# A change to a kernel

A Trainium2 kernel in raw Bass. Each change is traced through the code before it is run; then its result is given, and at the end why.

## The inputs

From the reference program:

~~~python
kernel_name = 'mk_recurrent_d1_jaxref_r8_4167d1'
~~~

The reference program's inputs, by name, type and shape:

~~~text
L0_attn_x: float32 [2, 1024, 128]
L0_attn_W_qkv: float32 [4, 128, 3072]
L0_attn_W_r: float32 [4, 128, 1024]
L0_attn_W_o: float32 [4, 1024, 128]
L0_attn_u: float32 [16, 64]
L0_attn_v: float32 [16, 64]
L0_attn_ln1_g: float32 [4, 128]
L0_attn_ln1_b: float32 [4, 128]
L0_attn_W_ff1: float32 [4, 128, 512]
L0_attn_b_ff1: float32 [4, 512]
L0_attn_W_ff2: float32 [4, 512, 128]
L0_attn_b_ff2: float32 [4, 128]
L0_attn_ln2_g: float32 [4, 128]
L0_attn_ln2_b: float32 [4, 128]
L0_ffn_w_router: float32 [8, 128]
L0_ffn_w_up: float32 [8, 512, 128]
L0_ffn_b_up: float32 [8, 512]
L0_ffn_w_down: float32 [8, 128, 512]
L0_ffn_b_down: float32 [8, 128]
~~~

## The kernel

This version passes the check below. Parts that the changes do not touch are left out, as marked.

~~~python
from contextlib import ExitStack
import concourse.bass as bass
from concourse import mybir
LAYERS, BATCH, SEQ, D, HEADS, DH, FF = 4, 2, 1024, 128, 16, 64, 512
EXPERTS, UP = 8, 512
PAIRS = HEADS // 2
# ... lines 7 to 16 stand in the diff
    f32r = mybir.dt.float32r
    ALU = mybir.AluOpType
    ACT = mybir.ActivationFunctionType
    AX = mybir.AxisListType.X
    SCALE = DH ** -0.5
    EPS = 1e-5
    ctx = ExitStack()
    with ctx:
        def sb(name, shape, dt=f32):
            return ctx.enter_context(nc.sbuf_tensor(name, shape, dt))
        def sem(name):
            return ctx.enter_context(nc.semaphore(name))
# ... lines 29 to 32 left out
        c_dram = nc.dram_tensor("c_scratch", [HEADS, 2, SEQ], f32).ap()
        rowsum_dram = nc.dram_tensor("rowsum_scratch", [PAIRS, 2, SEQ], f32).ap()
# ... lines 35 to 40 left out
        hT = sb("hT", [D, SEQ])
        h_hi = sb("h_hi", [D, SEQ], f32r)
        h_lo = sb("h_lo", [D, SEQ], f32r)
        big = sb("big", [128, 8 * SEQ])
# ... lines 45 to 50 left out
        q1 = sb("q1", [128, 2, 2, SEQ], f32r)
        q2 = sb("q2", [128, 2, 2, SEQ], f32r)
        k1 = sb("k1", [128, 2, 2, SEQ], f32r)
        k2 = sb("k2", [128, 2, 2, SEQ], f32r)
        qm = sb("qm", [128, 2, SEQ], f32r)
        kq_hi = sb("kq_hi", [128, 2, SEQ], f32r)
        kq_lo = sb("kq_lo", [128, 2, SEQ], f32r)
        v_slot = sb("v_slot", [128, 2, KT, 128])
# ... lines 59 to 65 stand in the diff
        rc_hi = sb("rc_hi", [128, 128], f32r)
        rc_lo = sb("rc_lo", [128, 128], f32r)
        rrow = sb("rrow", [2 * HEADS, SEQ], f32r)
# ... lines 69 to 71 left out
        rs_l = sb("rs_l", [128, 4])
# ... lines 73 to 80 stand in the diff
        lg = sb("lg", [128, 16, EXPERTS])
        w_rt = sb("w_rt", [D, EXPERTS])
        tie = sb("tie", [128, EXPERTS, EXPERTS])
        rt1 = sb("rt1", [128, 16, EXPERTS])
# ... lines 85 to 91 stand in the diff
        xT = flat_acc[:, 0:SEQ]
        yT = flat_probs[:, 0:SEQ].rearrange("p (t n) -> p t n", n=128)
        xn = big[:, 0:TOK]
        gacc = big[:, TOK:2 * TOK]
        gate_b = [big[:, TOK * (2 + i):TOK * (3 + i)] for i in range(2)]
# ... lines 97 to 104 left out
        bank = [ctx.enter_context(nc.psum_tensor(f"bank{i}", [128, HALF], f32)) for i in range(4)]
        mxp = ctx.enter_context(nc.psum_tensor("mxp", [128, 2, HALF], f32))
        pv = ctx.enter_context(nc.psum_tensor("pv", [128, HALF], f32))
        pj = ctx.enter_context(nc.psum_tensor("pj", [128, HALF], f32))
        acc_bank = [pv, pj]
        consts = sem("consts_loaded")
        ready0 = sem("constants_ready")
        seeded = sem("semaphores_seeded")
        x_in = sem("x_loaded")
        ln_t, ln_var, ln_rs, ln_y, ln_b, ln_out = (sem(s) for s in (
            "ln_transposed", "ln_variance", "ln_rstd", "ln_normalised", "ln_back", "ln_out"))
        dve_chain, act_chain = sem("dve_chain"), sem("act_chain")
        xn_out = sem("xn_stored")
        lg_done, route_ln, route_ex, route_g, route_tr, route_cp, route_out = (sem(s) for s in (
            "logits", "route_sub", "route_exp", "route_gates", "route_transposed", "route_copied", "route_stored"))
        e_in = [sem("expert_loaded0"), sem("expert_loaded1")]
# ... lines 121 to 135 stand in the diff
        add_done = [sem("sum_added0"), sem("sum_added1")]
        pv_ev, sum_mm, sum_cp, sum_out = sem("pv_evacuated"), sem("sum_mm"), sem("sum_copied"), sem("sums_stored")
        rc_in, rc_chain, rc_done, rrow_in = sem("sums_loaded"), sem("rc_chain"), sem("rc_done"), sem("rc_rows")
# ... lines 139 to 146 stand in the diff
        @block.sync
        def _(sp):
            for s, k in SEEDS:
                sp.sem_inc(s, k)
            sp.sem_inc(seeded, 1)
# ... lines 152 to 155 left out
            sp.dma_start(st_rT, a["rT"]).then_inc(consts, 16)
# ... lines 157 to 166 left out
            with sp.Fori(0, EXPERTS // 2) as ep:
                for s in range(2):
# ... lines 169 to 173 left out
                    sp.dma_start(gate_b[s], route_dram[bass.ds(e, 1), :].broadcast_to([128, TOK])).then_inc(e_in[s], 16)
# ... lines 175 to 179 left out
            def load_w(m, l, p):
                sp.wait_ge(w_split, m + 1)
                sp.wait_ge(seeded, 1)
                sp.dma_start(w_raw[:, 0:2, :], a["W_qkv"][l, :, 0:2 * SEQ].rearrange(
                    "d (t a n) -> d t a n", t=2, n=128)[:, :, p, :]).then_inc(wraw_in, 16)
# ... lines 185 to 208 stand in the diff
            def m_rows(m, s, half):
                sp.wait_ge(m_split, 2 * m + half + 1)
                for h in range(2):
# ... lines 212 to 266 stand in the diff
                    sp.dma_start(raw(rrow[0:HEADS, :]), raw(rc_hi[:, :])).then_inc(rrow_in, 16)
                    sp.dma_start(raw(rrow[HEADS:2 * HEADS, :]), raw(rc_lo[:, :])).then_inc(rrow_in, 16)
                sp.wait_ge(ln_out, 4 * b * LAYERS + 4 * LAYERS + 4)
                sp.dma_start(st_wv, a["xT"].rearrange("d (b n) -> d b n", b=BATCH)[:, b, :]).then_inc(fin_in, 16)
                sp.dma_start(st_wk, g_dram[b]).then_inc(fin_in, 16)
                sp.wait_ge(fin_done, 2 * b + 4)
                sp.dma_start(out_t.rearrange("d (b n) -> d b n", b=BATCH)[:, b, :], st_t0).then_inc(res_out, 16)
            sp.wait_ge(res_out, BATCH * 16 + 16)
        @block.tensor
        def _(pe):
            def ln(H, half):
                for i in range(4):
                    t = half * 4 + i
                    last = nc.tensor.transpose(mxp[:, half, i * 128:(i + 1) * 128], xT[:, t * 128:(t + 1) * 128], ident[:, :])
                last.then_inc(ln_t, 1)
            def ln_back(H, half):
                pe.wait_ge(ln_y, H + 1)
                for i in range(4):
                    last = nc.tensor.transpose(mxp[:, half, i * 128:(i + 1) * 128], yT[:, half * 4 + i, :], ident[:, :])
# ... lines 286 to 302 left out
            for t in range(16):
                last = nc.tensor.transpose(bank[t // 4][0:EXPERTS, (t % 4) * 128:(t % 4 + 1) * 128], lg[:, t, :], ident[:, :])
# ... lines 305 to 307 left out
            with pe.Fori(0, EXPERTS // 2) as ep:
                for s in range(2):
# ... lines 310 to 315 left out
                    def down(tc):
                        pe.wait_ge(mo_acc, e * 4 + tc + 7)
                        pe.wait_ge(gelu_done, (e * 4 + tc) * 4 + 8)
                        for f in range(4):
                            last = nc.tensor.matmul(acc_bank[tc % 2][:, :], e_dn[s][:, f, :], e_h[tc % 2][:, f, :],
                                                    start=(f == 0), stop=(f == 3))
                        last.then_inc(down_done, 1)
                    pe.wait_ge(e_in[s], ep * 64 + 64)
                    up(0)
                    for tc in range(4):
# ... lines 326 to 334 stand in the diff
                ops = [(w_hi, w, h_hi), (w_hi, w, h_lo), (w_lo, w, h_hi)]
                if kind == "k":
                    ops += [(w_hi, 2, r_hi), (w_hi, 2, r_lo), (w_lo, 2, r_hi)]
                for j, (wt, k, x) in enumerate(ops):
                    last = nc.tensor.matmul(pj[:, :], wt[:, k, :], x[:, cols], start=(j == 0), stop=(j == len(ops) - 1))
# ... lines 340 to 358 stand in the diff
                                 start=False, stop=True).then_inc(st_done, 1)
            def sums(n, half):
                for h in range(2):
# ... lines 362 to 387 stand in the diff
                        pe.wait_ge(pv_ev, 2 * n + half + 1)
                    if step == 0:
# ... lines 390 to 424 stand in the diff
                            pe.wait_ge(v_ev, 16 * g + i - 3)
                        b_i = (i + 2) % 4
                        if i in (2, 3):
# ... lines 428 to 434 stand in the diff
                        max_tile(n0, 0, t)
                        t += 1
# ... lines 437 to 450 stand in the diff
                        if i < 2 * PAIRS:
                            if i >= 4:
                                pe.wait_ge(vec_norm, 2 * PAIRS * g + i - 3)
                            nc.tensor.matmul(bank[i % 4][:, :], sel[:, i // 2, :], rrow[:, (i % 2) * HALF:(i % 2 + 1) * HALF],
                                             start=True, stop=True).then_inc(bc_mm, 1)
                        if i >= 3:
                            o = i - 3
                            pe.wait_ge(vec_norm, 2 * PAIRS * g + o + 1)
                            last = nc.tensor.matmul(acc_bank[o % 2][:, :], w_o[:, o // 2, :],
                                                    vecT[:, o // 2, (o % 2) * HALF:(o % 2 + 1) * HALF],
# ... lines 461 to 467 left out
                    for half in range(2):
                        ln_back(H + half, half)
                        pe.wait_ge(ln_out, H + half + 1)
                        hs = slice(half * HALF, (half + 1) * HALF)
# ... lines 472 to 488 left out
        def _(act):
# ... lines 490 to 510 left out
            with act.Fori(0, EXPERTS // 2) as ep:
                for s in range(2):
                    e = ep * 2 + s
                    act.wait_ge(e_in[s], ep * 64 + 64)
                    for tc in range(4):
                        act.wait_ge(down_done, e * 4 + tc + 1)
                        for f in range(4):
                            act.wait_ge(up_done, (e * 4 + tc) * 4 + f + 1)
                            nc.scalar.activation(e_h[tc % 2][:, f, :], bank[f][:, :], ACT.Gelu,
                                                 bias=bias_e[:, s, f:f + 1]).then_inc(gelu_done, 1)
            act.wait_ge(mo_acc, 4 * EXPERTS + 8)
# ... lines 522 to 550 stand in the diff
                    act.wait_ge(sum_out, 32 * n + 1)
                nc.scalar.activation(srow[:, half * HALF:(half + 1) * HALF], pj[:, :], ACT.Copy).then_inc(sum_cp, 1)
            with act.Fori(0, BATCH) as b:
                with act.Fori(0, LAYERS) as l:
                    g = b * LAYERS + l
# ... lines 556 to 570 stand in the diff
                        if i >= 4 and c == 0:
                            act.wait_ge(v_out[t % 2], 64 * g + 16 * (t // 2))
                        nc.scalar.activation((st_t0, st_t1)[t % 2][:, c * HALF:(c + 1) * HALF], bank[(i + 2) % 4][:, :],
                                             ACT.Copy).then_inc(v_ev, 1)
# ... lines 575 to 585 stand in the diff
                        ln(H + half, half, None)
                    for half in range(2):
                        hs = slice(half * HALF, (half + 1) * HALF)
                        ln_finish(H + half, half, hT[:, hs], par[:, 0:1], par[:, 1:2])
                        for f in range(4):
                            act.wait_ge(f1_mm, 8 * g + 4 * half + f + 1)
                            nc.scalar.activation(hid[:, f, hs], bank[f][:, :], ACT.Relu, bias=par[:, 5 + f:6 + f])\
                                .then_inc(f1_act, 1)
                    for half in range(2):
                        hs = slice(half * HALF, (half + 1) * HALF)
# ... lines 596 to 599 left out
                    for half in range(2):
                        hs = slice(half * HALF, (half + 1) * HALF)
                        ln_finish(H + 2 + half, half, hT[:, hs], par[:, 2:3], par[:, 3:4])
        @block.vector
        def _(dve):
# ... lines 605 to 667 left out
            with dve.Fori(0, EXPERTS // 2) as ep:
                for s in range(2):
                    e = ep * 2 + s
                    dve.wait_ge(e_in[s], ep * 64 + 64)
                    for tc in range(4):
# ... lines 673 to 675 left out
                        nc.vector.scalar_tensor_tensor(e_tmp, acc_bank[tc % 2][:, :], bias_e[:, s, 4:5], gate_b[s][:, ts],
                                                       op0=ALU.add, op1=ALU.mult).then_inc(wc_chain, 1)
                        dve.wait_ge(wc_chain, e * 4 + tc + RC + 1)
                        nc.vector.tensor_tensor(gacc[:, ts], gacc[:, ts], e_tmp, ALU.add).then_inc(mo_acc, 1)
            dve.wait_ge(sig, 1)
            nc.vector.tensor_tensor(gacc, gacc, gate_b[0], ALU.mult).then_inc(gfin, 1)
            WC0 = RC + 4 * EXPERTS
            def lo_half(m, i):
                kq, c = i // 2, i % 2
                cs = slice(c * HALF, (c + 1) * HALF)
                dve.wait_ge(hi_done, 4 * m + i + 1)
# ... lines 687 to 715 stand in the diff
                        nc.vector.tensor_copy(ac, pr).then_inc(add_done[0], 1)
# ... lines 717 to 752 stand in the diff
                    nc.vector.tensor_copy(rc_hi[:, :], rc[:, :]).then_inc(rc_chain, 1)
                    dve.wait_ge(rc_chain, 2 * g + 2)
                    nc.vector.tensor_tensor(rc_lo[:, :], rc[:, :], rc_hi[:, :].bitcast(f32), ALU.subtract).then_inc(rc_done, 1)
                    dve.wait_ge(pv_ev, 2 * (n0 + PAIRS) + 1)
                    for i in range(2 * PAIRS):
                        v = vecT[:, i // 2, (i % 2) * HALF:(i % 2 + 1) * HALF]
                        dve.wait_ge(bc_mm, 2 * PAIRS * g + i + 1)
# ... lines 760 to 766 stand in the diff
                            ln(4 * g + 4 + 2 * k + half, half, None)
                dve.wait_ge(ln_out, 4 * b * LAYERS + 4 * LAYERS + 4)
                dve.wait_ge(fin_in, b * 32 + 32)
                nc.vector.tensor_tensor(st_t0, hT[:, :], st_wk, ALU.mult).then_inc(fin_done, 1)
                dve.wait_ge(fin_done, 2 * b + 3)
                nc.vector.tensor_tensor(st_t0, st_t0, st_wv, ALU.add).then_inc(fin_done, 1)
        @block.gpsimd
        def _(pool):
            pool.wait_ge(seeded, 1)
            pool.wait_ge(ready0, 3)
            def split_w(m):
                pool.wait_ge(wraw_in, 32 * m + 32)
                pool.wait_ge(proj, 4 * m + 1)
                nc.gpsimd.tensor_tensor(w_hi[:, :, :], w_raw[:, :, :], zeros[:, 0:384].rearrange("p (a n) -> p a n", a=3),
                                        ALU.add).then_inc(split_chain, 1)
# ... lines 782 to 792 stand in the diff
                        nc.gpsimd.tensor_tensor(ac, pr, zeros[:, :], ALU.add).then_inc(add_done[1], 1)
                    else:
                        pool.wait_ge(add_done[1], 16 * n + step + 2)
                        nc.gpsimd.tensor_tensor(ac, ac, pr, ALU.add).then_inc(add_done[1], 1)
                    if split2 and step == SPLIT_AT:
                        split_w(n + 2)
            with pool.Fori(0, BATCH) as b:
                with pool.Fori(0, LAYERS) as l:
# ... lines 801 to 811 stand in the diff
    ang = pos[:, None] * freq[None, :].astype(np.float32)
    return np.ascontiguousarray(np.concatenate([np.sin(ang), np.cos(ang)], axis=-1).T.astype(np.float32))
def kernel(**inputs):
# ... lines 815 to 820 left out
    sel = np.zeros((2 * HEADS, PAIRS, 128), np.float32)
# ... lines 822 to 851 left out
~~~

## The check

Each version is built for the chip and then run in the instruction-level simulator with its race detector on. The run must end, and the outputs must be finite and agree with the reference within bounds. A version can fail by a data race, a semaphore race, a deadlock, NaN or inf, wrong values, a read of memory that it has not written, or a refusal by the build. The simulator fills memory that was never written with NaN and refuses most reads of bytes that still belong to an earlier tile. The race detector takes semaphore waits and drains, with what follows from them, as order. Queue order serves between TensorE's matmuls and transposes, except in the row-tile case below; on another engine it does not order a compute instruction's write after an earlier compute instruction's read, whatever the distance. It also counts as data races, when nothing orders them, two engines on one PSUM bank and 32-partition quadrant, reads included; two matmuls from different row tiles of one tiling mode into one bank and quadrant; and two Pool instructions in which different Q7 cores both read or both write the same 16 partitions, the cores being counted from each operand's start partition. A wait on an engine's compute instruction covers its earlier compute instructions. Most reads of SBUF or PSUM bytes last written under another tensor's name are refused, padding included.

## Change 1, to the kernel above

~~~diff
--- before.py
+++ after.py
@@ -7,10 +7,13 @@
 KT = SEQ // 128
 HALF = 512
 TOK = BATCH * SEQ
-MX_TILES = 16
+MX_TILES = 32
 PROJ = [("k", 0), ("k", 1), ("q", 0), ("q", 1)]
-MX_AT = [0, 0, 0, 0, 0, 0, 1, 2, 1, 2, 1, 2, 1, 2, 2, 2]
-SPLIT_AT = 6
+PROJ_AT = {6: 0, 7: 1, 11: 2, 13: 3}
+MX_AT = [0, 0, 0, 2, 3, 2, 3, 2, 3, 2, 3, 2, 3, 2, 3, 2]
+SPLIT_AT = 3
+EXP0 = 64
+TAIL_AT = 1
 SUM_AT = 9
 def build(nc, a, out_t):
     f32 = mybir.dt.float32
@@ -59,7 +62,8 @@
         w_raw = sb("w_raw", [D, 3, 128])
         w_hi = sb("w_hi", [D, 3, 128], f32r)
         w_lo = sb("w_lo", [D, 3, 128], f32r)
-        mx = sb("mx", [128, 2, 2, 4])
+        mx = sb("mx", [128, 2, 2, 4, 2])
+        mx_all = sb("mx_all", [128, 2, 2, 4])
         m_hl = sb("m_hl", [128, 2, 2, 2, 4], f32r)
         srow = sb("srow", [128, SEQ])
         rc = sb("rc", [128, 128])
@@ -73,8 +77,7 @@
         rs_y = sb("rs_y", [128, 4])
         rs_t = sb("rs_t", [128, 3, 4])
         rstd = sb("rstd", [128, 4])
-        c_hi = sb("c_hi", [HEADS, SEQ], f32r)
-        c_lo = sb("c_lo", [HEADS, SEQ], f32r)
+        c_hl = sb("c_hl", [HEADS, 2, SEQ], f32r)
         wku = sb("wku", [D, HEADS])
         wrv = sb("wrv", [D, HEADS])
         bias_e = sb("bias_e", [128, 2, 5])
@@ -85,7 +88,7 @@
         rt2 = sb("rt2", [128, 16, EXPERTS])
         rt3 = sb("rt3", [128, 16])
         vecT = big[:, :].rearrange("p (a n) -> p a n", a=PAIRS)
-        st_wv, st_wk, st_wr, st_rT, st_u, st_v, st_t0, st_t1 = (big[:, SEQ * i:SEQ * (i + 1)] for i in range(8))
+        st_wv, st_rT, st_t0, st_t1, st_wk, st_wr, st_u, st_v = (big[:, SEQ * i:SEQ * (i + 1)] for i in range(8))
         hid = big[:, 0:4 * SEQ].rearrange("p (f n) -> p f n", f=4)
         flat_acc = acc[:, :, :, :].rearrange("p a b n -> p (a b n)")
         flat_probs = probs[:, :, :].rearrange("p a n -> p (a n)")
@@ -121,15 +124,15 @@
         up_done, gelu_done, down_done, mo_acc = (sem(s) for s in ("up_done", "gelu_done", "down_done", "expert_added"))
         sig, gfin, g_out = sem("sigmoid_done"), sem("gate_final"), sem("gate_stored")
         h_in = sem("h_loaded")
-        layer_in, weights_in = sem("stage_a_loaded"), sem("layer_weights_loaded")
+        cw_in, layer_in, weights_in = sem("c_weights_loaded"), sem("stage_a_loaded"), sem("layer_weights_loaded")
         hh_done, hl_done = sem("h_hi_done"), sem("h_lo_done")
         wc_done, wc_chain = sem("c_weights_done"), sem("c_weights_chain")
         c_mm, c_hi_done, c_lo_done, c_out = sem("c_mm"), sem("c_hi_done"), sem("c_lo_done"), sem("c_stored")
         v_mm, v_ev, v_out = sem("v_mm"), sem("v_evacuated"), [sem("v_stored0"), sem("v_stored1")]
         wraw_in, w_split, proj = sem("w_raw_loaded"), sem("w_split"), sem("projected")
         hi_done, lo_done = sem("proj_hi_done"), sem("proj_lo_done")
-        dup_k, dup_q, v_in = sem("k_tiles_written"), sem("q_tiles_written"), sem("v_slot_loaded")
-        m_chain, split_chain = sem("m_hi_done"), sem("w_hi_done")
+        max_tiles, score_tiles, v_in = sem("max_tiles_written"), sem("score_tiles_written"), sem("v_slot_loaded")
+        m_chain, split_chain = sem("m_chain"), sem("w_hi_done")
         mx_mm, mx_red, m_split = sem("max_tile"), sem("max_reduced"), sem("max_split")
         m_row = [sem("m_rows0"), sem("m_rows1")]
         st_done, exp_done, pv_done = sem("scores"), sem("exps"), sem("pv_step")
@@ -139,8 +142,9 @@
         bc_mm, vec_norm, op_done, x1_done = sem("rc_broadcast"), sem("vec_normalised"), sem("out_projected"), sem("residual_done")
         f1_mm, f1_act, f2_mm, x2_done = sem("ff1_mm"), sem("ff1_act"), sem("ff2_mm"), sem("ff2_out")
         fin_in, fin_mul, fin_done, res_out = sem("final_loaded"), sem("final_mul"), sem("final_done"), sem("result_stored")
-        SEEDS = [(exp_done, 4), (pv_done, 2), (add_done[0], 2), (add_done[1], 2), (sum_cp, 1), (pv_ev, 1),
-                 (sum_mm, 3), (sum_out, 1), (dup_k, 1), (dup_q, 1), (mx_mm, 1), (mx_red, 1),
+        SEEDS = [(exp_done, EXP0 + 4), (pv_done, 2), (add_done[0], 2), (add_done[1], 2), (sum_cp, 1), (pv_ev, 1),
+                 (sum_mm, 3), (sum_out, 1), (max_tiles, 1), (score_tiles, 1), (mx_mm, 1), (mx_red, 2),
+                 (st_done, 1), (op_done, 1),
                  (proj, 1), (w_split, 1), (m_row[0], 1), (m_row[1], 1),
                  (mo_acc, 8), (gelu_done, 4), (down_done, 2), (fin_done, 2), (res_out, 16)]
         block = ctx.enter_context(nc.Block())
@@ -185,24 +189,21 @@
                 sp.dma_start(w_raw[:, 2, :], a["W_r"][l].rearrange("d (a n) -> d a n", n=128)[:, p, :]).then_inc(wraw_in, 16)
             def raw(x):
                 return x.bitcast(f32)
-            def k_tiles(m, p, s):
-                sp.wait_ge(lo_done, 4 * m + 2)
-                sp.wait_ge(sum_mm, 2 * m + 1)
+            def tiles(m, s, c_rows):
+                sp.wait_ge(lo_done, 4 * m + 4)
+                sp.wait_ge(mx_mm, 32 * m + 1)
                 for h in range(2):
-                    hi, lo = (raw(x[64 * h:64 * h + 64, 0, :]) for x in (kq_hi, kq_lo))
-                    sp.dma_start(raw(k1[0:64, s, h, :]), hi).then_inc(dup_k, 16)
-                    sp.dma_start(raw(k1[64:128, s, h, :]), lo).then_inc(dup_k, 16)
-                    sp.dma_start(raw(k2[0:64, s, h, :]), hi).then_inc(dup_k, 16)
-                    sp.dma_start(raw(k2[64:66, s, h, :]), c_dram[2 * p + h]).then_inc(dup_k, 16)
-            def q_tiles(m, s):
-                sp.wait_ge(lo_done, 4 * m + 4)
-                sp.wait_ge(mx_mm, 16 * m + 1)
+                    hs = slice(64 * h, 64 * h + 64)
+                    sp.dma_start(raw(k2[0:64, s, h, :]), raw(kq_hi[hs, 0, :])).then_inc(max_tiles, 16)
+                    sp.dma_start(raw(qm[0:64, h, :]), raw(kq_hi[hs, 1, :])).then_inc(max_tiles, 16)
+                    c_rows(h)
                 for h in range(2):
-                    hi, lo = (raw(x[64 * h:64 * h + 64, 1, :]) for x in (kq_hi, kq_lo))
-                    sp.dma_start(raw(qm[0:64, h, :]), hi).then_inc(dup_q, 16)
-                    sp.dma_start(raw(q1[0:64, s, h, :]), hi).then_inc(dup_q, 16)
-                    sp.dma_start(raw(q1[64:128, s, h, :]), hi).then_inc(dup_q, 16)
-                    sp.dma_start(raw(q2[0:64, s, h, :]), lo).then_inc(dup_q, 16)
+                    hs = slice(64 * h, 64 * h + 64)
+                    sp.dma_start(raw(k1[0:64, s, h, :]), raw(kq_hi[hs, 0, :])).then_inc(score_tiles, 16)
+                    sp.dma_start(raw(k1[64:128, s, h, :]), raw(kq_lo[hs, 0, :])).then_inc(score_tiles, 16)
+                    sp.dma_start(raw(q1[0:64, s, h, :]), raw(kq_hi[hs, 1, :])).then_inc(score_tiles, 16)
+                    sp.dma_start(raw(q1[64:128, s, h, :]), raw(kq_hi[hs, 1, :])).then_inc(score_tiles, 16)
+                    sp.dma_start(raw(q2[0:64, s, h, :]), raw(kq_lo[hs, 1, :])).then_inc(score_tiles, 16)
             def load_v(g, m, p, s):
                 sp.dma_start(v_slot[:, s, :, :], v_dram.rearrange(
                     "t k (a n) -> k t a n", n=128)[:, :, p, :]).then_inc(v_in, 16)
@@ -212,55 +213,71 @@
                     for i in range(2):
                         sp.dma_start(raw(q2[66 + i:67 + i, s, h, half * HALF:(half + 1) * HALF]),
                                      raw(m_hl[:, half, h, i, :])).then_inc(m_row[half], 16)
-            def unit(g, l, p, s, prep, split2):
-                n = g * PAIRS + p
-                if split2:
-                    load_w(n + 2, l, p + 2)
-                if prep:
-                    k_tiles(n + 1, p + 1, 1 - s)
-                    q_tiles(n + 1, 1 - s)
-                    load_v(g, n + 1, p + 1, 1 - s)
-                    m_rows(n + 1, 1 - s, 0)
-                    m_rows(n + 1, 1 - s, 1)
+            def store_sums(n, p):
                 sp.wait_ge(sum_cp, 2 * n + 3)
                 for h in range(2):
                     sp.dma_start(rowsum_dram.rearrange("a h n -> h a n")[h, p, :], srow[64 * h:64 * h + 1, :]).then_inc(sum_out, 16)
+            def unit(g, l, p, s, prev=True, proj2=True, nxt=True):
+                n = g * PAIRS + p
+                if proj2:
+                    load_w(n + 2, l, p + 2)
+                if nxt:
+                    sp.wait_ge(st_done, 32 * n + 1)
+                    tiles(n + 1, 1 - s, lambda h: sp.dma_start(
+                        raw(k2[64:66, 1 - s, h, :]), c_dram[2 * p + 2 + h]).then_inc(max_tiles, 16))
+                    sp.wait_ge(pv_done, 16 * n + 2)
+                    load_v(g, n + 1, p + 1, 1 - s)
+                if prev:
+                    store_sums(n - 1, p - 1)
+                if nxt:
+                    m_rows(n + 1, 1 - s, 0)
+                    m_rows(n + 1, 1 - s, 1)
             with sp.Fori(0, BATCH) as b:
                 sp.wait_ge(res_out, 16 * b + 16)
                 sp.wait_ge(fin_done, 2 * b + 2)
                 sp.dma_start(hT[:, :], xn_dram[b]).then_inc(h_in, 16)
                 with sp.Fori(0, LAYERS) as l:
                     g = b * LAYERS + l
+                    load_w(g * PAIRS, l, 0)
+                    sp.wait_ge(op_done, 2 * g + 1)
+                    sp.dma_start(st_wk, a["W_qkv"][l, :, SEQ:2 * SEQ]).then_inc(cw_in, 16)
+                    sp.dma_start(st_u, a["u"].broadcast_to([128, SEQ])).then_inc(cw_in, 16)
+                    sp.dma_start(st_wr, a["W_r"][l]).then_inc(cw_in, 16)
+                    sp.dma_start(st_v, a["v"].broadcast_to([128, SEQ])).then_inc(cw_in, 16)
                     sp.wait_ge(ln_out, 4 * g + 4)
-                    load_w(g * PAIRS, l, 0)
-                    sp.dma_start(st_wk, a["W_qkv"][l, :, SEQ:2 * SEQ]).then_inc(layer_in, 16)
-                    sp.dma_start(st_wr, a["W_r"][l]).then_inc(layer_in, 16)
-                    sp.dma_start(st_u, a["u"].broadcast_to([128, SEQ])).then_inc(layer_in, 16)
-                    sp.dma_start(st_v, a["v"].broadcast_to([128, SEQ])).then_inc(layer_in, 16)
+                    sp.wait_ge(seeded, 1)
                     sp.dma_start(st_rT, a["rT"]).then_inc(layer_in, 16)
                     sp.dma_start(st_wv, a["W_qkv"][l, :, 2 * SEQ:3 * SEQ]).then_inc(layer_in, 16)
+                    load_w(g * PAIRS + 1, l, 1)
                     sp.dma_start(w_o[:, :, :], a["W_o"][l].rearrange("(a p) d -> p a d", p=128)).then_inc(weights_in, 16)
                     sp.dma_start(w_f1[:, :], a["W_ff1"][l]).then_inc(weights_in, 16)
                     sp.dma_start(w_f2[:, :, :], a["W_ff2"][l].rearrange("(c p) d -> p c d", p=128)).then_inc(weights_in, 16)
                     sp.dma_start(par[:, :], a["par"][l]).then_inc(weights_in, 16)
-                    load_w(g * PAIRS + 1, l, 1)
                     sp.wait_ge(c_lo_done, 2 * g + 2)
                     sp.wait_ge(c_hi_done, 2 * g + 2)
-                    sp.dma_start(c_dram[:, 0, :], raw(c_hi[:, :])).then_inc(c_out, 16)
-                    sp.dma_start(c_dram[:, 1, :], raw(c_lo[:, :])).then_inc(c_out, 16)
-                    sp.wait_ge(c_out, 32 * g + 32)
-                    k_tiles(g * PAIRS, 0, 0)
-                    q_tiles(g * PAIRS, 0)
+                    def first_c(h):
+                        sp.dma_start(raw(k2[64:66, 0, h, :]), raw(c_hl[h:h + 1, :, :])).then_inc(max_tiles, 16)
+                    tiles(g * PAIRS, 0, first_c)
+                    sp.dma_start(c_dram[:, 0, :], raw(c_hl[:, 0, :])).then_inc(c_out, 16)
+                    sp.dma_start(c_dram[:, 1, :], raw(c_hl[:, 1, :])).then_inc(c_out, 16)
                     m_rows(g * PAIRS, 0, 0)
                     for i in range(2):
                         sp.wait_ge(v_out[i], 64 * g + 64)
                     load_v(g, g * PAIRS, 0, 0)
                     m_rows(g * PAIRS, 0, 1)
-                    with sp.Fori(0, PAIRS // 2 - 1) as j:
-                        unit(g, l, j * 2, 0, True, True)
-                        unit(g, l, j * 2 + 1, 1, True, True)
-                    unit(g, l, PAIRS - 2, 0, True, False)
-                    unit(g, l, PAIRS - 1, 1, False, False)
+                    sp.wait_ge(c_out, 32 * g + 32)
+                    with sp.Fori(0, 1) as p:
+                        unit(g, l, p, 0, prev=False)
+                    with sp.Fori(0, 2) as j:
+                        unit(g, l, j * 2 + 1, 1)
+                        unit(g, l, j * 2 + 2, 0)
+                    with sp.Fori(5, 6) as p:
+                        unit(g, l, p, 1)
+                    with sp.Fori(6, 7) as p:
+                        unit(g, l, p, 0, proj2=False)
+                    with sp.Fori(7, 8) as p:
+                        unit(g, l, p, 1, proj2=False, nxt=False)
+                    store_sums(g * PAIRS + 7, 7)
                     sp.wait_ge(sum_out, 32 * PAIRS * (g + 1) + 1)
                     sp.dma_start(rc[:, :], rowsum_dram.rearrange("a h (c n) -> (a h c) n", n=128)).then_inc(rc_in, 16)
                     sp.wait_ge(rc_done, g + 1)
@@ -326,9 +343,9 @@
                         if tc < 3:
                             up(tc + 1)
                         down(tc)
-            def project(m, i):
+            def project(m, i, after=(1, 2, 3)):
                 kind, c = PROJ[i]
-                if i:
+                if i in after:
                     pe.wait_ge(lo_done, 4 * m + i)
                 cols = slice(c * HALF, (c + 1) * HALF)
                 w = 1 if kind == "k" else 0
@@ -340,19 +357,18 @@
                 last.then_inc(proj, 1)
             def max_tile(m, s, t):
                 if t == 0:
-                    pe.wait_ge(dup_k, 128 * m + 129)
-                    pe.wait_ge(dup_q, 128 * m + 129)
-                half, h, j = t // 8, t // 4 % 2, t % 4
-                pe.wait_ge(mx_red, 16 * m + t + 1)
+                    pe.wait_ge(max_tiles, 96 * m + 97)
+                half, h, j, c = t // 16, t // 8 % 2, t // 2 % 4, t % 2
+                pe.wait_ge(mx_red, 32 * m + t + 1)
                 w = qm[0:66, h, half * HALF:(half + 1) * HALF].rearrange("p (q j) -> p j q", j=4)[:, j, :]
-                for c in range(2):
-                    last = nc.tensor.matmul(mxp[:, c, :], w, k2[0:66, s, h, c * HALF:(c + 1) * HALF], start=True, stop=True)
-                last.then_inc(mx_mm, 1)
+                nc.tensor.matmul(mxp[:, c, :], w, k2[0:66, s, h, c * HALF:(c + 1) * HALF],
+                                 start=True, stop=True).then_inc(mx_mm, 1)
             def scores(n, s, i):
                 half, kt, h = i // 16, i // 2 % 8, i % 2
                 if i % 16 == 0:
                     pe.wait_ge(m_row[half], 64 * n + 65)
-                pe.wait_ge(exp_done, 32 * n + i + 1)
+                    pe.wait_ge(score_tiles, 160 * n + 161)
+                pe.wait_ge(exp_done, EXP0 + 32 * n + i + 1)
                 ks, qs = slice(kt * 128, (kt + 1) * 128), slice(half * HALF, (half + 1) * HALF)
                 nc.tensor.matmul(bank[i % 4][:, :], k1[:, s, h, ks], q1[:, s, h, qs], start=True, stop=False)
                 nc.tensor.matmul(bank[i % 4][:, :], k2[0:68, s, h, ks], q2[0:68, s, h, qs],
@@ -362,26 +378,30 @@
                     pe.wait_ge(add_done[h], 16 * n + 8 * half + 10)
                     last = nc.tensor.matmul(pj[64 * h:64 * h + 64, :], ones[:, :], acc[:, half, h, :], start=True, stop=True)
                 last.then_inc(sum_mm, 1)
-            def unit(g, p, s, prep):
+            def unit(g, p, s, prev=True, proj2=True, nxt=True):
                 n = g * PAIRS + p
                 t = 0
                 for step in range(16):
                     half, kt = step // 8, step % 8
-                    if prep and step == 0:
-                        pe.wait_ge(w_split, n + 3)
-                        pe.wait_ge(sum_cp, 2 * n + 1)
-                    if prep and step < 4:
-                        project(n + 1, step)
-                    if prep and MX_AT[step] > 1:
+                    tiles = MX_AT[step] if nxt else 0
+                    if proj2 and step in PROJ_AT:
+                        i = PROJ_AT[step]
+                        if i == 0:
+                            pe.wait_ge(w_split, n + 4)
+                            pe.wait_ge(sum_cp, 2 * n + 1)
+                        if i == 2:
+                            pe.wait_ge(sum_cp, 2 * n + 2)
+                        project(n + 2, i, after=(1, 3))
+                    if tiles > 0:
                         max_tile(n + 1, 1 - s, t)
                         t += 1
                     if step < 15:
                         scores(n, s, 2 * step + 2)
                         scores(n, s, 2 * step + 3)
-                    elif prep:
+                    elif nxt:
                         scores(n + 1, 1 - s, 0)
                         scores(n + 1, 1 - s, 1)
-                    if prep and MX_AT[step] > 0:
+                    if tiles > 1:
                         max_tile(n + 1, 1 - s, t)
                         t += 1
                     if kt == 0:
@@ -390,35 +410,41 @@
                         pe.wait_ge(v_in, 16 * n + 16)
                     for h in range(2):
                         i = 2 * step + h
-                        pe.wait_ge(exp_done, 32 * n + i + 5)
+                        pe.wait_ge(exp_done, EXP0 + 32 * n + i + 5)
                         last = nc.tensor.matmul(pv[64 * h:64 * h + 64, :], v_slot[:, s, kt, 64 * h:64 * h + 64],
                                                 probs[:, i % 4, :], start=(kt == 0), stop=(kt == 7))
                     last.then_inc(pv_done, 1)
+                    if tiles > 2:
+                        max_tile(n + 1, 1 - s, t)
+                        t += 1
+                    if prev and step == TAIL_AT:
+                        if nxt:
+                            pe.wait_ge(lo_done, 4 * n + 8)
+                        pe.wait_ge(sum_cp, 2 * n)
+                        sums(n - 1, 1)
                     if step == SUM_AT:
-                        if prep:
-                            pe.wait_ge(lo_done, 4 * n + 8)
+                        if proj2:
+                            pe.wait_ge(lo_done, 4 * n + 10)
                         pe.wait_ge(sum_cp, 2 * n + 1)
                         sums(n, 0)
-                pe.wait_ge(sum_cp, 2 * n + 2)
-                sums(n, 1)
             with pe.Fori(0, BATCH) as b:
                 with pe.Fori(0, LAYERS) as l:
                     g = b * LAYERS + l
                     n0 = g * PAIRS
                     pe.wait_ge(ln_out, 4 * g + 4)
-                    pe.wait_ge(hh_done, g + 1)
-                    pe.wait_ge(hl_done, g + 1)
                     pe.wait_ge(w_split, n0 + 2)
                     for i in range(4):
+                        if i < 2:
+                            pe.wait_ge(hh_done, 2 * g + i + 1)
+                            pe.wait_ge(hl_done, 2 * g + i + 1)
                         project(n0, i)
-                        if i == 1:
-                            pe.wait_ge(wc_done, g + 1)
-                            for half in range(2):
-                                hs = slice(half * HALF, (half + 1) * HALF)
-                                nc.tensor.matmul(bank[half][0:HEADS, :], wku[:, :], hT[:, hs], start=True, stop=False)
-                                nc.tensor.matmul(bank[half][0:HEADS, :], wrv[:, :], st_rT[:, hs], start=False, stop=True)\
-                                    .then_inc(c_mm, 1)
-                    pe.wait_ge(layer_in, 96 * g + 96)
+                    pe.wait_ge(layer_in, 32 * g + 32)
+                    pe.wait_ge(wc_done, g + 1)
+                    for half in range(2):
+                        hs = slice(half * HALF, (half + 1) * HALF)
+                        nc.tensor.matmul(bank[half][0:HEADS, :], wku[:, :], hT[:, hs], start=True, stop=False)
+                        nc.tensor.matmul(bank[half][0:HEADS, :], wrv[:, :], st_rT[:, hs], start=False, stop=True)\
+                            .then_inc(c_mm, 1)
                     t = 0
                     for i in range(16):
                         if i >= 4:
@@ -428,7 +454,15 @@
                             pe.wait_ge(c_lo_done, 2 * g + i - 1)
                         nc.tensor.matmul(bank[b_i][:, :], hT[:, (i // 2) * 128:(i // 2 + 1) * 128],
                                          st_wv[:, (i % 2) * HALF:(i % 2 + 1) * HALF], start=True, stop=True).then_inc(v_mm, 1)
-                        if i >= 6:
+                        if i >= 7:
+                            for _ in range(2):
+                                max_tile(n0, 0, t)
+                                t += 1
+                    pe.wait_ge(w_split, n0 + 3)
+                    for i in range(4):
+                        pe.wait_ge(lo_done, 4 * (n0 + 1) + i)
+                        project(n0 + 1, i, after=())
+                        if t < MX_TILES:
                             max_tile(n0, 0, t)
                             t += 1
                     while t < MX_TILES:
@@ -437,14 +471,22 @@
                     pe.wait_ge(v_ev, 16 * g + 16)
                     scores(n0, 0, 0)
                     scores(n0, 0, 1)
-                    with pe.Fori(0, PAIRS // 2 - 1) as j:
-                        unit(g, j * 2, 0, True)
-                        unit(g, j * 2 + 1, 1, True)
-                    unit(g, PAIRS - 2, 0, True)
-                    unit(g, PAIRS - 1, 1, False)
+                    with pe.Fori(0, 1) as p:
+                        unit(g, p, 0, prev=False)
+                    with pe.Fori(0, 2) as j:
+                        unit(g, j * 2 + 1, 1)
+                        unit(g, j * 2 + 2, 0)
+                    with pe.Fori(5, 6) as p:
+                        unit(g, p, 1)
+                    with pe.Fori(6, 7) as p:
+                        unit(g, p, 0, proj2=False)
+                    with pe.Fori(7, 8) as p:
+                        unit(g, p, 1, proj2=False, nxt=False)
+                    pe.wait_ge(sum_cp, 2 * (n0 + 7) + 2)
+                    sums(n0 + 7, 1)
                     pe.wait_ge(rrow_in, 32 * g + 32)
                     pe.wait_ge(weights_in, 64 * g + 64)
-                    pe.wait_ge(exp_done, 32 * (n0 + PAIRS) + 4)
+                    pe.wait_ge(exp_done, EXP0 + 32 * (n0 + PAIRS) + 4)
                     pe.wait_ge(sum_cp, 2 * (n0 + PAIRS) + 1)
                     pe.wait_ge(pv_ev, 2 * (n0 + PAIRS) + 1)
                     for i in range(2 * PAIRS + 3):
@@ -522,29 +564,33 @@
             nc.scalar.activation(gate_b[0], gacc, ACT.Sigmoid).then_inc(sig, 1)
             def hi_half(m, i):
                 kq, c = i // 2, i % 2
-                if i % 2 == 0:
-                    act.wait_ge((dup_k, dup_q)[kq], 128 * m + 1)
+                if i == 0:
+                    act.wait_ge(max_tiles, 96 * m + 1)
+                    act.wait_ge(score_tiles, 160 * m + 1)
                 act.wait_ge(proj, 4 * m + i + 2)
                 nc.scalar.activation(kq_hi[:, kq, c * HALF:(c + 1) * HALF], pj[:, :], ACT.Copy).then_inc(hi_done, 1)
-            def unit(g, p, s, prep):
+            def unit(g, p, prev=True, proj2=True):
                 n = g * PAIRS + p
                 for step in range(16):
-                    half, kt = step // 8, step % 8
                     act.wait_ge(pv_done, 16 * n + step + 1)
                     for h in range(2):
                         act.wait_ge(add_done[h], 16 * n + step + 1)
                         i = 2 * step + h
-                        act.wait_ge(st_done, 32 * n + i + 1)
+                        act.wait_ge(st_done, 32 * n + i + 2)
                         nc.scalar.activation(probs[:, i % 4, :], bank[i % 4][:, :], ACT.Exp, scale=SCALE).then_inc(exp_done, 1)
-                    if prep and step < 4:
-                        hi_half(n + 1, step)
-                    if step == SUM_AT:
+                    if prev and step == 0:
+                        evacuate(n - 1, p - 1, 1)
+                    if step == 8:
+                        evacuate(n, p, 0)
+                    if proj2 and step in PROJ_AT:
+                        hi_half(n + 2, PROJ_AT[step])
+                    if prev and step == TAIL_AT + 1:
+                        sum_copy(n - 1, 1)
+                    if step == SUM_AT + 1:
                         sum_copy(n, 0)
-                    if kt == 7:
-                        act.wait_ge(pv_done, 16 * n + step + 3)
-                        nc.scalar.activation(big[:, bass.ds(p * SEQ + half * HALF, HALF)],
-                                             pv[:, :], ACT.Copy).then_inc(pv_ev, 1)
-                sum_copy(n, 1)
+            def evacuate(n, p, half):
+                act.wait_ge(pv_done, 16 * n + 8 * half + 10)
+                nc.scalar.activation(big[:, bass.ds(p * SEQ + half * HALF, HALF)], pv[:, :], ACT.Copy).then_inc(pv_ev, 1)
             def sum_copy(n, half):
                 act.wait_ge(sum_mm, 2 * n + half + 4)
                 if half == 0:
@@ -556,15 +602,15 @@
                     n0 = g * PAIRS
                     act.wait_ge(h_in, b * 16 + 16)
                     act.wait_ge(ln_out, 4 * g + 4)
-                    nc.scalar.activation(h_hi[:, :], hT[:, :], ACT.Copy).then_inc(hh_done, 1)
-                    for i in range(2):
+                    for half in range(2):
+                        hs = slice(half * HALF, (half + 1) * HALF)
+                        nc.scalar.activation(h_hi[:, hs], hT[:, hs], ACT.Copy).then_inc(hh_done, 1)
+                    for i in range(4):
                         hi_half(n0, i)
                     for half in range(2):
                         act.wait_ge(c_mm, 2 * g + half + 1)
-                        nc.scalar.activation(c_hi[:, half * HALF:(half + 1) * HALF], bank[half][0:HEADS, :], ACT.Copy)\
+                        nc.scalar.activation(c_hl[:, 0, half * HALF:(half + 1) * HALF], bank[half][0:HEADS, :], ACT.Copy)\
                             .then_inc(c_hi_done, 1)
-                    for i in range(2, 4):
-                        hi_half(n0, i)
                     for i in range(16):
                         t, c = i // 2, i % 2
                         act.wait_ge(v_mm, 16 * g + i + 1)
@@ -575,11 +621,20 @@
                         if c:
                             act.wait_ge(v_ev, 16 * g + i + 1)
                             act.dma_start(v_dram[t], (st_t0, st_t1)[t % 2]).then_inc(v_out[t % 2], 16)
-                    with act.Fori(0, PAIRS // 2 - 1) as j:
-                        unit(g, j * 2, 0, True)
-                        unit(g, j * 2 + 1, 1, True)
-                    unit(g, PAIRS - 2, 0, True)
-                    unit(g, PAIRS - 1, 1, False)
+                    for i in range(4):
+                        hi_half(n0 + 1, i)
+                    with act.Fori(0, 1) as p:
+                        unit(g, p, prev=False)
+                    with act.Fori(0, 4) as j:
+                        unit(g, j + 1)
+                    with act.Fori(5, 6) as p:
+                        unit(g, p)
+                    with act.Fori(6, 7) as p:
+                        unit(g, p, proj2=False)
+                    with act.Fori(7, 8) as p:
+                        unit(g, p, proj2=False)
+                    evacuate(n0 + 7, 7, 1)
+                    sum_copy(n0 + 7, 1)
                     H = 4 * g + 4
                     act.wait_ge(weights_in, 64 * g + 64)
                     for half in range(2):
@@ -687,29 +742,30 @@
                 nc.vector.tensor_tensor(kq_lo[:, kq, cs], pj[:, :], kq_hi[:, kq, cs].bitcast(f32), ALU.subtract)\
                     .then_inc(lo_done, 1)
             def max_reduce(m, t):
-                half, h, j = t // 8, t // 4 % 2, t % 4
-                dve.wait_ge(mx_mm, 16 * m + t + 2)
-                nc.vector.reduce_max(mx[:, half, h, j:j + 1], mxp[:, :, :].rearrange("p c n -> p (c n)"), AX).then_inc(mx_red, 1)
-                if t % 8 == 7:
-                    dve.wait_ge(mx_red, 16 * m + t + 2)
+                half, h, j, c = t // 16, t // 8 % 2, t // 2 % 4, t % 2
+                dve.wait_ge(mx_mm, 32 * m + t + 2)
+                nc.vector.reduce_max(mx[:, half, h, j, c:c + 1], mxp[:, c, :], AX).then_inc(mx_red, 1)
+                if t % 16 == 15:
+                    dve.wait_ge(mx_red, 32 * m + t + 3)
+                    nc.vector.tensor_tensor(mx_all[:, half, :, :], mx[:, half, :, :, 0], mx[:, half, :, :, 1],
+                                            ALU.max).then_inc(m_chain, 1)
+                    dve.wait_ge(m_chain, 4 * m + 2 * half + 1)
                     dve.wait_ge(m_row[half], 64 * m + 1)
-                    nc.vector.tensor_scalar(m_hl[:, half, :, 0, :], mx[:, half, :, :], -1.0, None, ALU.mult).then_inc(m_chain, 1)
-                    dve.wait_ge(m_chain, 2 * m + half + 1)
-                    nc.vector.scalar_tensor_tensor(m_hl[:, half, :, 1, :], mx[:, half, :, :], -1.0,
+                    nc.vector.tensor_scalar(m_hl[:, half, :, 0, :], mx_all[:, half, :, :], -1.0, None, ALU.mult).then_inc(m_chain, 1)
+                    dve.wait_ge(m_chain, 4 * m + 2 * half + 2)
+                    nc.vector.scalar_tensor_tensor(m_hl[:, half, :, 1, :], mx_all[:, half, :, :], -1.0,
                                                    m_hl[:, half, :, 0, :].bitcast(f32), op0=ALU.mult,
                                                    op1=ALU.subtract).then_inc(m_split, 1)
-            def unit(g, p, s, prep):
+            def unit(g, p, proj2=True, nxt=True):
                 n = g * PAIRS + p
                 t = 0
                 for step in range(16):
                     half, kt = step // 8, step % 8
-                    if prep and MX_AT[step] > 1:
+                    tiles = MX_AT[step] if nxt else 0
+                    for _ in range(min(tiles, 2)):
                         max_reduce(n + 1, t)
                         t += 1
-                    if prep and MX_AT[step] > 0:
-                        max_reduce(n + 1, t)
-                        t += 1
-                    dve.wait_ge(exp_done, 32 * n + 2 * step + 5)
+                    dve.wait_ge(exp_done, EXP0 + 32 * n + 2 * step + 5)
                     pr, ac = probs[:, 2 * step % 4, :], acc[:, half, 0, :]
                     if kt == 0:
                         dve.wait_ge(sum_mm, 2 * n + half + 2)
@@ -717,36 +773,47 @@
                     else:
                         dve.wait_ge(add_done[0], 16 * n + step + 2)
                         nc.vector.tensor_tensor(ac, ac, pr, ALU.add).then_inc(add_done[0], 1)
-                    if prep and step < 4:
-                        lo_half(n + 1, step)
+                    if proj2 and step in PROJ_AT:
+                        lo_half(n + 2, PROJ_AT[step])
+                    if tiles > 2:
+                        max_reduce(n + 1, t)
+                        t += 1
             with dve.Fori(0, BATCH) as b:
                 with dve.Fori(0, LAYERS) as l:
                     g = b * LAYERS + l
                     n0 = g * PAIRS
-                    dve.wait_ge(hh_done, g + 1)
-                    nc.vector.tensor_tensor(h_lo[:, :], hT[:, :], h_hi[:, :].bitcast(f32), ALU.subtract).then_inc(hl_done, 1)
-                    dve.wait_ge(layer_in, 96 * g + 96)
+                    for half in range(2):
+                        hs = slice(half * HALF, (half + 1) * HALF)
+                        dve.wait_ge(hh_done, 2 * g + half + 1)
+                        nc.vector.tensor_tensor(h_lo[:, hs], hT[:, hs], h_hi[:, hs].bitcast(f32), ALU.subtract).then_inc(hl_done, 1)
+                    lo_half(n0, 0)
+                    dve.wait_ge(cw_in, 64 * g + 64)
                     for i, (w, uv, o) in enumerate(((st_wk, st_u, wku), (st_wr, st_v, wrv))):
-                        nc.vector.tensor_tensor((st_t0, st_t1)[i], w, uv, ALU.mult).then_inc(wc_chain, 1)
+                        nc.vector.tensor_tensor(w, w, uv, ALU.mult).then_inc(wc_chain, 1)
+                        lo_half(n0, i + 1)
                         dve.wait_ge(wc_chain, WC0 + 2 * g + i + 1)
-                        last = nc.vector.tensor_reduce(o[:, :], (st_t0, st_t1)[i].rearrange("p (h d) -> p h d", d=DH), AX, ALU.add)
+                        last = nc.vector.tensor_reduce(o[:, :], w.rearrange("p (h d) -> p h d", d=DH), AX, ALU.add)
                     last.then_inc(wc_done, 1)
-                    for i in range(2):
-                        lo_half(n0, i)
+                    lo_half(n0, 3)
                     for half in range(2):
                         dve.wait_ge(c_hi_done, 2 * g + half + 1)
                         hs = slice(half * HALF, (half + 1) * HALF)
-                        nc.vector.tensor_tensor(c_lo[:, hs], bank[half][0:HEADS, :], c_hi[:, hs].bitcast(f32), ALU.subtract)\
+                        nc.vector.tensor_tensor(c_hl[:, 1, hs], bank[half][0:HEADS, :], c_hl[:, 0, hs].bitcast(f32), ALU.subtract)\
                             .then_inc(c_lo_done, 1)
-                    for i in range(2, 4):
-                        lo_half(n0, i)
-                    for t in range(MX_TILES):
+                    for t in range(18):
                         max_reduce(n0, t)
-                    with dve.Fori(0, PAIRS // 2 - 1) as j:
-                        unit(g, j * 2, 0, True)
-                        unit(g, j * 2 + 1, 1, True)
-                    unit(g, PAIRS - 2, 0, True)
-                    unit(g, PAIRS - 1, 1, False)
+                    for i in range(4):
+                        lo_half(n0 + 1, i)
+                        max_reduce(n0, 18 + i)
+                    for t in range(22, MX_TILES):
+                        max_reduce(n0, t)
+                    with dve.Fori(0, 3) as j:
+                        unit(g, j * 2)
+                        unit(g, j * 2 + 1)
+                    with dve.Fori(6, 7) as p:
+                        unit(g, p, proj2=False)
+                    with dve.Fori(7, 8) as p:
+                        unit(g, p, proj2=False, nxt=False)
                     dve.wait_ge(rc_in, 16 * g + 16)
                     nc.vector.reciprocal(rc[:, :], rc[:, :]).then_inc(rc_chain, 1)
                     dve.wait_ge(rc_chain, 2 * g + 1)
@@ -760,7 +827,7 @@
                         nc.vector.tensor_tensor(v, bank[i % 4][:, :], v, ALU.mult).then_inc(vec_norm, 1)
                     for half in range(2):
                         hs = slice(half * HALF, (half + 1) * HALF)
-                        dve.wait_ge(op_done, 2 * g + half + 1)
+                        dve.wait_ge(op_done, 2 * g + half + 2)
                         nc.vector.tensor_tensor(xT[:, hs], acc_bank[half][:, :], hT[:, hs], ALU.add).then_inc(x1_done, 1)
                     for k in range(2):
                         for half in range(2):
@@ -782,11 +849,11 @@
                 pool.wait_ge(split_chain, m + 1)
                 nc.gpsimd.tensor_tensor(w_lo[:, :, :], w_raw[:, :, :], w_hi[:, :, :].bitcast(f32), ALU.subtract)\
                     .then_inc(w_split, 1)
-            def unit(g, p, s, split2):
+            def unit(g, p, split2):
                 n = g * PAIRS + p
                 for step in range(16):
                     half, kt = step // 8, step % 8
-                    pool.wait_ge(exp_done, 32 * n + 2 * step + 6)
+                    pool.wait_ge(exp_done, EXP0 + 32 * n + 2 * step + 6)
                     pr, ac = probs[:, (2 * step + 1) % 4, :], acc[:, half, 1, :]
                     if kt == 0:
                         pool.wait_ge(sum_mm, 2 * n + half + 2)
@@ -801,11 +868,13 @@
                     g = b * LAYERS + l
                     split_w(g * PAIRS)
                     split_w(g * PAIRS + 1)
-                    with pool.Fori(0, PAIRS // 2 - 1) as j:
-                        unit(g, j * 2, 0, True)
-                        unit(g, j * 2 + 1, 1, True)
-                    unit(g, PAIRS - 2, 0, False)
-                    unit(g, PAIRS - 1, 1, False)
+                    with pool.Fori(0, 3) as j:
+                        unit(g, j * 2, True)
+                        unit(g, j * 2 + 1, True)
+                    with pool.Fori(6, 7) as p:
+                        unit(g, p, False)
+                    with pool.Fori(7, 8) as p:
+                        unit(g, p, False)
 def position_encoding(np):
     pos = np.arange(SEQ - 1, -1, -1, dtype=np.float32)
     freq = np.float32(1.0) / np.power(np.float32(10000.0), np.arange(0, D, 2, dtype=np.float32) / np.float32(D))
~~~

### Trace

1. The diff, hunk by hunk.
 - Constants: 32 max tiles, new `PROJ_AT`, `MX_AT`, `SPLIT_AT=3`, `EXP0=64`, `TAIL_AT=1`.
 - SBUF: `mx` grows a chunk axis, `mx_all` is new, and `c_hi`/`c_lo` become `c_hl`. The `st_*` slots of `big` are reordered.
 - Semaphores: `cw_in`, `max_tiles` and `score_tiles` are new, and `st_done`, `op_done`, `mx_red` and `exp_done` get new seeds.
 - SP: `tiles` replaces `k_tiles`/`q_tiles`, and `load_v` gets its own wait. Row sums are stored one unit later, and the c weights load earlier.
 - PE: projections run two units ahead, max tiles are one bank each, and half-1 sums move to the next unit's step 1.
 - ACT, DVE and Pool follow the same schedule.

2. Counts. `MX_AT` sums to 2+3+2+3+2+3+2+3+2+3+2+3+2 = 32. `max_tiles` gets 2 heads × 3 DMAs × 16 = 96, and `score_tiles` 2×5×16 = 160; the waits 96m+97 and 160n+161 match seed 1. `cw_in` is 4×16 = 64 and `layer_in` 2×16 = 32. `exp_done` starts at 68, so `scores` i=4 of unit 0 needs 69, one exp. ACT's `st_done, 32 * n + i + 2` matches seed 1. `op_done` thresholds move by one with the seed.

3. `mxp` banks. Tile t writes bank t%2 and waits `mx_red` 32m+t+1, seed 2, so t=2 needs the reduce of t=0. The reduce reads only `mxp[:, c, :]`. Do PE and DVE share a bank? No: PE is on the other bank until that reduce has counted.

4. `mx_all`. Can unit m+1's `tensor_tensor` overwrite it before the subtract of m has read it? For half 0, tile 15 of m+1 is issued at step 9 of unit m, after `scores(m,0)` waited `m_row[0]` 64m+65, whose DMAs waited `m_split`. For half 1, tile 31 comes at step 15, after `scores(m,16)` waited `m_row[1]` at step 7. Ordered. `mx` itself is freed by the `m_chain` wait.

5. `pj` in unit n. Step 1: `sums(n-1,1)` waits `lo_done` 4n+8 (all of projection n+1) and `sum_cp` 2n. Step 6: `project(n+2,0)` waits `sum_cp` 2n+1, so the tail is copied. Step 7 waits `lo_done` 4(n+2)+1. Step 9 waits 4n+10, which is 4(n+2)+2. Step 11 waits `sum_cp` 2n+2, and step 13 waits `lo_done` 4(n+2)+3. Each user follows the last reader. Unit 7 has no projection and still waits `sum_cp` 2n.

6. Deadlock at step 6. DVE reduces two tiles, adds, then does `lo_half(n+2,0)` and the third reduce. PE issues the projection first and the third tile after PV. `hi_half` needs `tiles(n+1)`, which needs `lo_done` 4n+8 and `mx_mm` 32(n+1)+1, both from unit n-1. No cycle. In the prologue, DVE's lo/reduce 18..21 pattern mirrors PE's project/max pattern.

7. `big`. The c weights land in slots 4..7 after `op_done` 2g+1, when the out-projection has read `vecT`; `hid` holds only slots 0..3. At g=0 slots 4..7 were `gate_b`. The waits after the MoE are in left-out lines; the passing SP already loads over those slots. Slots 2 and 3 as `st_t0`/`st_t1` are freed for evacuation because PV waits `v_in`, whose DMA waited both `v_out`.

8. `c_hl`. `first_c` copies `c_hl[h:h+1, :, :]`, 2048 elements, into `k2[64:66, 0, h, :]`, also 2048 in the same order; existing DMAs also match by element count (`rrow` from `rc_hi`). Both parts are waited by `c_hi_done` and `c_lo_done`.

9. `load_v`. One semaphore, `v_in`, gets +16 per load, and PE's `pe.wait_ge(v_in, 16 * n + 16)` at step 0 of unit n is the only wait on it shown. What orders `load_v(n+1)` after that wait? In the earlier text `load_v` follows `q_tiles(n+1)`, whose `lo_done` 4(n+1)+4 comes from projections at steps 0..3 of unit n. `project(n+1,3)` at step 3 is issued after PE's `v_in` wait at step 0, so load n had landed before load n+1 started.

10. In the new text the waits before `load_v(g, n + 1, ...)`, apart from `seeded` 1, are these:
 - `w_split` n+3, from Pool's split of n+1;
 - `st_done` 32n+1, the scores of n-1;
 - `lo_done` 4(n+1)+4, from the projection now made in unit n-1;
 - `mx_mm` 32(n+1)+1, the max tiles of n, the last at step 15 of unit n-1;
 - `pv_done` 16n+2, PV of unit n-1.

 None lies after step 0 of unit n on PE, so none implies the `v_in` wait.

11. First trip, n=0. `load_v(0)` is issued, then `m_rows(0,0,1)`, the `c_out` wait and unit 0. `pv_done` 16·0+2 is met by its seed 2. `tiles(1)` needs `lo_done` 8 and `mx_mm` 33, all prologue work. So load 1 may be issued with load 0 unwaited, and PE's `v_in >= 16` can be met by increments of either. Middle trip, n=3: load 3 is issued in unit 2, load 4 on `pv_done` 50, the end of unit 2, while PE's `v_in >= 64` comes in unit 3. The same gap. n=6 is alike, and unit 7 loads nothing.

12. Does the shared SP queue close it? The Trainium skill's DMA page says that completion is not FIFO per issuing engine, and that two DMAs in flight sharing one semaphore let a wait pass before the earlier data has landed. So the queue gives no order. Do `m_rows(n)` or `store_sums` imply it? `m_split` comes from reduces and `sum_cp` 2n+1 from sums of n-1; `store_sums` also stands after `load_v` in the text. Neither follows the `v_in` wait.

13. Other batches: could `tiles(n+1)` disturb `score_tiles` 160n+161? `hi_half(n+1,0)` waited `score_tiles` 160(n+1)+1 before the `lo_done` that `tiles(n+1)` needs, so batch n was complete. `wraw_in` is separated by `w_split`, and `sum_out` by `sum_copy`'s wait. Only `v_in` lost its separation.

14. Weighing: banks, aliases, counts and the pipeline order close. What remains is `v_in`, where increments of load n+1 are not ordered with PE's wait for load n. A data race on `v_slot` follows from the same gap, but the semaphore is met first. In time the loads may be well apart, which leaves room for a pass if only actual overlap counts. The forecast is a semaphore race on `v_in`.

Verdict before the run: it fails with a semaphore race (chance of passing: 27 in 100).

### Result

The version failed with a semaphore race.

~~~text
SemaphoreRace: SP (I-357) increments semaphore 152:v_slot_loaded from 16 to 32 and is not ordered after PE (I-1511)'s wait for it >= 16, which can be met by SP (I-293) (incremented it to 16) and also by this update: on hardware the wait may pass after either.
~~~

## Trying a fix

Steps 9 to 12 found it: I-293 is load 0, I-357 load 1, and I-1511 PE's wait for 16 on `v_slot_loaded`. `pv_done` 16n+2 precedes that wait; 16n+3 is PV step 0 of unit n, behind it, so one count supplies the order in every unit.

~~~diff
--- before.py
+++ after.py
@@ -226,5 +226,5 @@
                     tiles(n + 1, 1 - s, lambda h: sp.dma_start(
                         raw(k2[64:66, 1 - s, h, :]), c_dram[2 * p + 2 + h]).then_inc(max_tiles, 16))
-                    sp.wait_ge(pv_done, 16 * n + 2)
+                    sp.wait_ge(pv_done, 16 * n + 3)
                     load_v(g, n + 1, p + 1, 1 - s)
                 if prev:
~~~

With seed 2, `pv_done` reaches 16n+3 only by a matmul that PE issues after its `v_in` wait, so load n+1 follows that wait. PV step 0 needs load n and the first exps, not load n+1, `store_sums(n - 1)` or `m_rows(n + 1)`, so no cycle appears. `tiles` stays ahead of the wait, and seeds and totals are unchanged. The main risk is a second fault in this large rewrite that the early stop hid. Chance of passing: 77 in 100.

The patched version passed the check.

The run confirms that waiting for PV step 0 of unit n before load n+1 removes the reported race and brings no deadlock in the simulator; the patched version was not run on a chip. It cures the fault. The price is overlap: load n+1 now waits for that PV step, though reuse of the slot needs only PV of unit n-1. `store_sums(n - 1)` and `m_rows(n + 1)` behind it on SP already needed work that PE issues after that step: the sums of step 1, and max tile 15 of step 9.

## Why change 1 failed

The message applies the checker's rule, and the Trainium skill's DMA page gives the ground for it: an increment that can satisfy an earlier load's wait must be ordered after that wait, or after the increments which that wait counted.

In the earlier kernel `load_v` followed `q_tiles`, whose `lo_done` needed projections issued after that unit's step-0 wait on PE. Moving the projections a unit further ahead took that order away.

A chip could be harmed: the same page says that a later DMA's early engine completions can fill the count and let stale data be read (this kernel not run there).

The trace in hindsight. Steps 9 to 11 decided it, with step 12's point that the queue gives no order. Step 12 is wrong in one point: `sum_cp` 2n+1 comes from `sums(n - 1, 1)`, which PE now issues at step 1 of unit n, so it does follow the `v_in` wait of step 0. Its conclusion stands because `store_sums` comes after `load_v` on SP.

The result settles step 14's doubt whether distance in time would excuse the gap: the checker asks for order. The `v_slot` read race that step 14 derives comes from the same gap and was not reported; in the patched version load n+1 starts only after the wait for load n has passed.

Step 7 rested partly on left-out lines for the first layer's use of `big`, and its remark that the passing SP already loads over slots 4..7 is too wide: in the printed lines its layer loads reach only slots 4 and 5 of them (`st_u` and `st_v`).

To carry over. When a pipeline change moves work a stage earlier, recheck each semaphore shared by successive DMA loads that the consumer awaits one by one: the next load must still be issued only after the consumer's wait for the previous one or after the previous load has fully landed, or each slot needs its own semaphore.
